# Feed-forward schedule of the transformer layers: expansion and contraction reordered by half, with the previous group's finishing work and the next layer's keys moved between the halves

A Trainium2 kernel in raw Bass, reviewed for correctness before it was run.

## The reference

~~~python
import numpy as np
import jax
import jax.numpy as jnp
def _softmax(x, axis=-1):
    return jax.nn.softmax(x, axis=axis)
def _gelu(x):
    return jax.nn.gelu(x, approximate=True)
def _silu(x):
    return jax.nn.silu(x)
def _sigmoid(x):
    return jax.nn.sigmoid(x)
def _layernorm(x, axis=-1, eps=1e-05):
    m = jnp.mean(x, axis=axis, keepdims=True)
    v = jnp.var(x, axis=axis, keepdims=True)
    return (x - m) / jnp.sqrt(v + eps)
def _scatter_add(tgt, idx, src, axis=0):
    return tgt.at[idx].add(src)
def _segment_sum(src, seg, n):
    return jax.ops.segment_sum(src, seg, n)
kernel_name = 'mk_gnn_resnorm_d2_gnn_r32_e14e48'
def setup_inputs(seed: int=0):
    np.random.seed(seed)
    _w = jnp.asarray
    def _rec_inputs():
        import jax
        import jax.numpy as jnp
        _gk = jax.random.key(seed)
        x = -0.0005121 + 1.001 * jax.random.normal(jax.random.fold_in(_gk, 1), (3125, 64), jnp.float32)
        src = jax.random.randint(jax.random.fold_in(_gk, 2), (100000,), 0, 3125, jnp.int32)
        dst = jnp.minimum((3125 * jax.random.uniform(jax.random.fold_in(_gk, 3), (100000,)) ** 2.0).astype(jnp.int32), 99999)
        _o = jnp.argsort(dst, stable=True)
        src = src[_o]
        dst = dst[_o]
        edge_attr_3 = 0.000669165 + 0.999965 * jax.random.normal(jax.random.fold_in(_gk, 11), (100000, 3), jnp.float32)
        edge_weight1 = jax.random.uniform(jax.random.fold_in(_gk, 13), (100000, 1), jnp.float32, 0.0, 9.99999)
        return (x, src, dst, edge_attr_3, edge_weight1)
    x, src, dst, edge_attr_3, edge_weight1 = _rec_inputs()
    def _L0_gnn_setup():
        import jax, jax.numpy as jnp
        import numpy as np
        N, E, L, HEADS, HID = (50000, 18750, 4, 8, 128)
        IN_C, OUT_C = (64, 64)
        D_HEAD = HID // HEADS
        def _layer_norm(x, g, b, eps=1e-05):
            m = jnp.mean(x, axis=-1, keepdims=True)
            v = jnp.mean((x - m) ** 2, axis=-1, keepdims=True)
            return (x - m) * jax.lax.rsqrt(v + eps) * g + b
        def _transformer_conv(h, src, dst, Wq, bq, Wk, bk, Wv, bv, Ws, bs, Wbeta):
            n, f = h.shape
            q = (h @ Wq.T + bq)[dst].reshape(-1, HEADS, D_HEAD)
            k = (h @ Wk.T + bk)[src].reshape(-1, HEADS, D_HEAD)
            v = (h @ Wv.T + bv)[src].reshape(-1, HEADS, D_HEAD)
            alpha = jnp.sum(q * k, axis=-1) / float(np.sqrt(D_HEAD))
            amax = jax.ops.segment_max(alpha, dst, num_segments=n)
            ex = jnp.exp(alpha - amax[dst])
            denom = jax.ops.segment_sum(ex, dst, num_segments=n)
            a = ex / (denom[dst] + 1e-16)
            out = jax.ops.segment_sum((a[:, :, None] * v).reshape(-1, f), dst, num_segments=n)
            x_r = h @ Ws.T + bs
            beta = jax.nn.sigmoid(jnp.concatenate([out, x_r, out - x_r], axis=-1) @ Wbeta.T)
            return beta * x_r + (1.0 - beta) * out
        def _forward(x, src, dst, Wi, bi, Wq, bq, Wk, bk, Wv, bv, Ws, bs, Wbeta, ln_g, ln_b, W1, b1, W2, b2, Wo, bo):
            h = jax.nn.gelu(x @ Wi.T + bi, approximate=False)
            for i in range(L):
                res = h
                h = _transformer_conv(h, src, dst, Wq[i], bq[i], Wk[i], bk[i], Wv[i], bv[i], Ws[i], bs[i], Wbeta[i])
                h = _layer_norm(h + res, ln_g[i], ln_b[i])
                res = h
                f = jax.nn.gelu(h @ W1[i].T + b1[i], approximate=False) @ W2[i].T + b2[i]
                h = f + res
            return h @ Wo.T + bo
        key = jax.random.key(seed)
        ks = jax.random.split(key, 24)
        rn = lambda k, shp, s=0.05: jax.random.normal(k, shp, jnp.float32) * s
        x = jax.random.normal(ks[0], (N, IN_C), jnp.float32)
        edge_index = jax.random.randint(ks[1], (2, E), 0, N, dtype=jnp.int64)
        return {'x': x, 'edge_index': edge_index, 'Wi': rn(ks[2], (HID, IN_C)), 'bi': jnp.zeros((HID,), jnp.float32), 'Wq': rn(ks[3], (L, HID, HID)), 'bq': jnp.zeros((L, HID), jnp.float32), 'Wk': rn(ks[4], (L, HID, HID)), 'bk': jnp.zeros((L, HID), jnp.float32), 'Wv': rn(ks[5], (L, HID, HID)), 'bv': jnp.zeros((L, HID), jnp.float32), 'Ws': rn(ks[6], (L, HID, HID)), 'bs': jnp.zeros((L, HID), jnp.float32), 'Wbeta': rn(ks[7], (L, 1, 3 * HID)), 'ln_g': jnp.ones((L, HID), jnp.float32), 'ln_b': jnp.zeros((L, HID), jnp.float32), 'W1': rn(ks[8], (L, 4 * HID, HID)), 'b1': jnp.zeros((L, 4 * HID), jnp.float32), 'W2': rn(ks[9], (L, HID, 4 * HID)), 'b2': jnp.zeros((L, HID), jnp.float32), 'Wo': rn(ks[10], (OUT_C, HID)), 'bo': jnp.zeros((OUT_C,), jnp.float32)}
    _L0_gnn_all = _L0_gnn_setup()
    _L0_gnn_in = {k: v for k, v in _L0_gnn_all.items() if k in ('Wi', 'bi', 'Wq', 'bq', 'Wk', 'bk', 'Wv', 'bv', 'Ws', 'bs', 'Wbeta', 'ln_g', 'ln_b', 'W1', 'b1', 'W2', 'b2', 'Wo', 'bo')}
    del _L0_gnn_all
    def _L1_gnn_setup():
        import jax, jax.numpy as jnp
        import numpy as np
        N, E, DIN, DOUT, NB = (50000, 25000, 64, 64, 16)
        MAX_RADIUS = 10.0
        key = jax.random.key(seed)
        ks = jax.random.split(key, 16)
        x = jax.random.normal(ks[0], (N, DIN), dtype=jnp.float32)
        edge_index = jax.random.randint(ks[1], (2, E), 0, N, dtype=jnp.int64)
        edge_vec = jax.random.normal(ks[2], (E, 3), dtype=jnp.float32)
        edge_len = jax.random.uniform(ks[3], (E, 1), dtype=jnp.float32) * MAX_RADIUS
        def lin(k, fan_in, fan_out):
            b = 1.0 / np.sqrt(fan_in)
            kw, kb = jax.random.split(k)
            W = jax.random.uniform(kw, (fan_in, fan_out), minval=-b, maxval=b, dtype=jnp.float32)
            bias = jax.random.uniform(kb, (fan_out,), minval=-b, maxval=b, dtype=jnp.float32)
            return (W, bias)
        mw1, mb1 = lin(ks[4], 2 * DIN + NB, 2 * DOUT)
        mw2, mb2 = lin(ks[5], 2 * DOUT, DOUT)
        uw1, ub1 = lin(ks[6], DIN + DOUT, DOUT)
        uw2, ub2 = lin(ks[7], DOUT, DOUT)
        ln_g = jnp.ones((DOUT,), dtype=jnp.float32)
        ln_b = jnp.zeros((DOUT,), dtype=jnp.float32)
        return {'x': x, 'edge_index': edge_index, 'edge_vec': edge_vec, 'edge_len': edge_len, 'mw1': mw1, 'mb1': mb1, 'mw2': mw2, 'mb2': mb2, 'uw1': uw1, 'ub1': ub1, 'uw2': uw2, 'ub2': ub2, 'ln_g': ln_g, 'ln_b': ln_b}
    _L1_gnn_all = _L1_gnn_setup()
    _L1_gnn_in = {k: v for k, v in _L1_gnn_all.items() if k in ('mw1', 'mb1', 'mw2', 'mb2', 'uw1', 'ub1', 'uw2', 'ub2', 'ln_g', 'ln_b')}
    del _L1_gnn_all
    return {'x': x, 'src': src, 'dst': dst, 'edge_attr_3': edge_attr_3, 'edge_weight1': edge_weight1, 'L0_gnn_Wi': _L0_gnn_in['Wi'], 'L0_gnn_bi': _L0_gnn_in['bi'], 'L0_gnn_Wq': _L0_gnn_in['Wq'], 'L0_gnn_bq': _L0_gnn_in['bq'], 'L0_gnn_Wk': _L0_gnn_in['Wk'], 'L0_gnn_bk': _L0_gnn_in['bk'], 'L0_gnn_Wv': _L0_gnn_in['Wv'], 'L0_gnn_bv': _L0_gnn_in['bv'], 'L0_gnn_Ws': _L0_gnn_in['Ws'], 'L0_gnn_bs': _L0_gnn_in['bs'], 'L0_gnn_Wbeta': _L0_gnn_in['Wbeta'], 'L0_gnn_ln_g': _L0_gnn_in['ln_g'], 'L0_gnn_ln_b': _L0_gnn_in['ln_b'], 'L0_gnn_W1': _L0_gnn_in['W1'], 'L0_gnn_b1': _L0_gnn_in['b1'], 'L0_gnn_W2': _L0_gnn_in['W2'], 'L0_gnn_b2': _L0_gnn_in['b2'], 'L0_gnn_Wo': _L0_gnn_in['Wo'], 'L0_gnn_bo': _L0_gnn_in['bo'], 'L1_gnn_mw1': _L1_gnn_in['mw1'], 'L1_gnn_mb1': _L1_gnn_in['mb1'], 'L1_gnn_mw2': _L1_gnn_in['mw2'], 'L1_gnn_mb2': _L1_gnn_in['mb2'], 'L1_gnn_uw1': _L1_gnn_in['uw1'], 'L1_gnn_ub1': _L1_gnn_in['ub1'], 'L1_gnn_uw2': _L1_gnn_in['uw2'], 'L1_gnn_ub2': _L1_gnn_in['ub2'], 'L1_gnn_ln_g': _L1_gnn_in['ln_g'], 'L1_gnn_ln_b': _L1_gnn_in['ln_b']}
def reference(x, src, dst, edge_attr_3, edge_weight1, L0_gnn_Wi, L0_gnn_bi, L0_gnn_Wq, L0_gnn_bq, L0_gnn_Wk, L0_gnn_bk, L0_gnn_Wv, L0_gnn_bv, L0_gnn_Ws, L0_gnn_bs, L0_gnn_Wbeta, L0_gnn_ln_g, L0_gnn_ln_b, L0_gnn_W1, L0_gnn_b1, L0_gnn_W2, L0_gnn_b2, L0_gnn_Wo, L0_gnn_bo, L1_gnn_mw1, L1_gnn_mb1, L1_gnn_mw2, L1_gnn_mb2, L1_gnn_uw1, L1_gnn_ub1, L1_gnn_uw2, L1_gnn_ub2, L1_gnn_ln_g, L1_gnn_ln_b):
    import jax
    import jax.numpy as jnp
    def _L0_gnn_ref(x, edge_index, Wi, bi, Wq, bq, Wk, bk, Wv, bv, Ws, bs, Wbeta, ln_g, ln_b, W1, b1, W2, b2, Wo, bo):
        import jax, jax.numpy as jnp
        import numpy as np
        N, E, L, HEADS, HID = (50000, 18750, 4, 8, 128)
        IN_C, OUT_C = (64, 64)
        D_HEAD = HID // HEADS
        def _layer_norm(x, g, b, eps=1e-05):
            m = jnp.mean(x, axis=-1, keepdims=True)
            v = jnp.mean((x - m) ** 2, axis=-1, keepdims=True)
            return (x - m) * jax.lax.rsqrt(v + eps) * g + b
        def _transformer_conv(h, src, dst, Wq, bq, Wk, bk, Wv, bv, Ws, bs, Wbeta):
            n, f = h.shape
            q = (h @ Wq.T + bq)[dst].reshape(-1, HEADS, D_HEAD)
            k = (h @ Wk.T + bk)[src].reshape(-1, HEADS, D_HEAD)
            v = (h @ Wv.T + bv)[src].reshape(-1, HEADS, D_HEAD)
            alpha = jnp.sum(q * k, axis=-1) / float(np.sqrt(D_HEAD))
            amax = jax.ops.segment_max(alpha, dst, num_segments=n)
            ex = jnp.exp(alpha - amax[dst])
            denom = jax.ops.segment_sum(ex, dst, num_segments=n)
            a = ex / (denom[dst] + 1e-16)
            out = jax.ops.segment_sum((a[:, :, None] * v).reshape(-1, f), dst, num_segments=n)
            x_r = h @ Ws.T + bs
            beta = jax.nn.sigmoid(jnp.concatenate([out, x_r, out - x_r], axis=-1) @ Wbeta.T)
            return beta * x_r + (1.0 - beta) * out
        def _forward(x, src, dst, Wi, bi, Wq, bq, Wk, bk, Wv, bv, Ws, bs, Wbeta, ln_g, ln_b, W1, b1, W2, b2, Wo, bo):
            h = jax.nn.gelu(x @ Wi.T + bi, approximate=False)
            for i in range(L):
                res = h
                h = _transformer_conv(h, src, dst, Wq[i], bq[i], Wk[i], bk[i], Wv[i], bv[i], Ws[i], bs[i], Wbeta[i])
                h = _layer_norm(h + res, ln_g[i], ln_b[i])
                res = h
                f = jax.nn.gelu(h @ W1[i].T + b1[i], approximate=False) @ W2[i].T + b2[i]
                h = f + res
            return h @ Wo.T + bo
        src, dst = (edge_index[0], edge_index[1])
        return _forward(x, src, dst, Wi, bi, Wq, bq, Wk, bk, Wv, bv, Ws, bs, Wbeta, ln_g, ln_b, W1, b1, W2, b2, Wo, bo)
    def _L1_gnn_ref(x, edge_index, edge_vec, edge_len, mw1, mb1, mw2, mb2, uw1, ub1, uw2, ub2, ln_g, ln_b):
        import jax, jax.numpy as jnp
        import numpy as np
        N, E, DIN, DOUT, NB = (50000, 25000, 64, 64, 16)
        MAX_RADIUS = 10.0
        src, dst = (edge_index[0], edge_index[1])
        dist = edge_len[:, 0]
        centers = jnp.linspace(0.0, MAX_RADIUS, NB)
        width = (centers[1] - centers[0]) * 0.5
        rbf = jnp.exp(-(dist[:, None] - centers) ** 2 / (2.0 * width ** 2))
        msg_in = jnp.concatenate([x[src], x[dst], rbf], axis=-1)
        msg = jax.nn.silu(msg_in @ mw1 + mb1) @ mw2 + mb2
        agg = jax.ops.segment_sum(msg, dst, num_segments=x.shape[0])
        cnt = jax.ops.segment_sum(jnp.ones((dst.shape[0],), dtype=x.dtype), dst, num_segments=x.shape[0])
        agg = agg / jnp.maximum(cnt, 1.0)[:, None]
        upd_in = jnp.concatenate([x, agg], axis=-1)
        out = jax.nn.silu(upd_in @ uw1 + ub1) @ uw2 + ub2
        mu = out.mean(-1, keepdims=True)
        var = ((out - mu) ** 2).mean(-1, keepdims=True)
        out = (out - mu) * jax.lax.rsqrt(var + 1e-05) * ln_g + ln_b
        return out
    edge_index = jnp.stack([src, dst])
    x = _layernorm(x + _L0_gnn_ref(x, edge_index, L0_gnn_Wi, L0_gnn_bi, L0_gnn_Wq, L0_gnn_bq, L0_gnn_Wk, L0_gnn_bk, L0_gnn_Wv, L0_gnn_bv, L0_gnn_Ws, L0_gnn_bs, L0_gnn_Wbeta, L0_gnn_ln_g, L0_gnn_ln_b, L0_gnn_W1, L0_gnn_b1, L0_gnn_W2, L0_gnn_b2, L0_gnn_Wo, L0_gnn_bo), axis=-1)
    x = _layernorm(x + _L1_gnn_ref(x, edge_index, edge_attr_3, edge_weight1, L1_gnn_mw1, L1_gnn_mb1, L1_gnn_mw2, L1_gnn_mb2, L1_gnn_uw1, L1_gnn_ub1, L1_gnn_uw2, L1_gnn_ub2, L1_gnn_ln_g, L1_gnn_ln_b), axis=-1)
    return x
_drawn_inputs = setup_inputs
def setup_inputs(seed=0):
    import zlib
    import numpy as np
    out = dict(_drawn_inputs(seed))
    spreads = {'L0_gnn_bi': (0.0, 0.1),
     'L0_gnn_bq': (0.0, 0.8),
     'L0_gnn_bk': (0.0, 0.8),
     'L0_gnn_bv': (0.0, 0.1),
     'L0_gnn_bs': (0.0, 0.1),
     'L0_gnn_ln_g': (1.0, 0.2),
     'L0_gnn_ln_b': (0.0, 0.1),
     'L0_gnn_b1': (0.0, 0.1),
     'L0_gnn_b2': (0.0, 0.1),
     'L0_gnn_bo': (0.0, 0.1),
     'L1_gnn_ln_g': (1.0, 0.2),
     'L1_gnn_ln_b': (0.0, 0.1)}
    factors = {'edge_weight1': 8.0, 'L0_gnn_Wq': 2.845, 'L0_gnn_Wk': 2.912, 'L1_gnn_mb1': 5.833}
    for name, (base, spread) in spreads.items():
        noise = np.random.default_rng([zlib.crc32(name.encode()), seed]).standard_normal(out[name].shape)
        drawn = base * np.exp(spread * noise) if base else spread * noise
        out[name] = jnp.asarray(drawn.astype(out[name].dtype))
    for name, factor in factors.items():
        out[name] = (out[name] * factor).astype(out[name].dtype)
    return out
~~~

## The kernel before

This version passed the check below.

Parts that the change does not touch are left out, as marked.

~~~python
from contextlib import ExitStack
import numpy as np
import concourse.bass as bass
from concourse import mybir
F32 = mybir.dt.float32
BF16 = mybir.dt.bfloat16
I32 = mybir.dt.int32
ALU = mybir.AluOpType
ACT = mybir.ActivationFunctionType
X = mybir.AxisListType.X
P = 128
N = 3125
E = 100000
L = 4
HEADS, DH = 8, 16
HID = HEADS * DH
NB = -(-N // P)
NPAD = NB * P
TILES = -(-E // P) + 2
PLACES = -(-E // P) + NB - 1
CH = 16
RING = 4
CHUNKS = -(-PLACES // CH)
V = CHUNKS * CH
VC = -(-V // P)
FULL, REM = CHUNKS // RING, CHUNKS % RING
G = 4
NG = CH // G
VW = DH + 1
KVW = HID + HEADS * VW
BW = 5
NI = NB // BW
NT = -(-NB // 4)
GW = BW * P
GA = BW * HEADS * VW
HALF = GW // 2
BIG = 1.0e30
RW = P + 4
SPAN = TILES
HEAD = 512
NEAR = RING
ROUNDS = 4
LAST_PLACES = PLACES - (CHUNKS - 1) * CH
LAST_NG = -(-LAST_PLACES // G)
START = (RING - 1) * NG + 1
NBASIS = 16
STACK = P // NBASIS
QS, BAND = 2 * HID, KVW
# ... lines 49 to 51 left out
XW = 65
FIN_W = P + 64 + XW + 1
ASKED = ((0, 0), (1, 0), (0, 1), (2, 0), (1, 1), (3, 0), (2, 1), (3, 1), (4, 0), (4, 1))
PARTS = ((0, 3), (3, 6), (6, 9), (9, 12), (12, 14), (14, 16))
WITHIN = [m for m, (_, end) in enumerate(PARTS) if end % G]
LAST_PARTS = [m for m, (first, _) in enumerate(PARTS) if first < LAST_PLACES]
LAST_HALVES = -(-LAST_PLACES // (CH // 2))
# ... lines 59 to 61 left out
def build_program(nc, a, out):
    with ExitStack() as ctx:
        def sb(name, shape, dt=F32):
            return ctx.enter_context(nc.sbuf_tensor(name, shape, dt))
        def sem(name):
            return ctx.enter_context(nc.semaphore(name))
        def sems(name, n):
            return [sem(f"{name}{k}") for k in range(n)]
        bank = [ctx.enter_context(nc.psum_tensor(f"bank{k}", [P, 512], F32)) for k in range(8)]
        kv_table = nc.dram_tensor("kv_table", [NPAD, KVW], F32, kind="Internal").ap()
        src_table = nc.dram_tensor("src_table", [NPAD, HID], F32, kind="Internal").ap()
        flat_dst = nc.dram_tensor("flat_dst", [VC * P * P + P], F32, kind="Internal").ap()
        flat_rst = nc.dram_tensor("flat_rst", [2, CH, VC * HEADS, RW], BF16, kind="Internal").ap()
        flat_len = nc.dram_tensor("flat_len", [VC * P * P], F32, kind="Internal").ap()
        flat_rel = nc.dram_tensor("flat_rel", [3, VC * P * P], BF16, kind="Internal").ap()
# ... lines 77 to 266 left out
        def landed(l, i, k, j):
            lost = min(max((j + 1) * G - LAST_PLACES, 0), G) if k == REM - 1 else 0
            short = lost if isinstance(i, int) and i == FULL else 0
            a_pass = G * (FULL + (k < REM)) - lost
            return 16 * a_pass * l + (16 * G * (i + 1) - 16 * short if isinstance(i, int) else 16 * G * i + 16 * G)
        def bc(ap, n):
            return ap.unsqueeze(1).to_broadcast([ap.shape[0], n, ap.shape[1]])
        def bcl(ap, n):
            return ap.unsqueeze(len(ap.shape)).to_broadcast([*ap.shape, n])
        def loaded(c, engine):
            _, values = nc.values_load_multi_w_load_instructions(
                place_blk[0:1, bass.ds(c * CH, CH)], [engine], min_val=0, max_val=NB - 1,
                skip_runtime_bounds_check_because="setup takes the minimum of every place's block and NB - 1, and counts from 0")
            return values
        block = ctx.enter_context(nc.Block())
        @block.sync
        def _(sp):
# ... lines 284 to 312 left out
            def load_layer(l):
                sp.wait_ge(h_new, START + 2 * NI * l)
                sp.dma_start(vec0[:, :], a["vec0"][bass.ds(l, 1), :].to_broadcast([P, VEC0_W])).then_inc(ld_layer, 16)
                sp.dma_start(cols[:, :], a["cols"][bass.ds(l * P, P), :]).then_inc(ld_layer, 16)
                sp.dma_start(w_1[:, :], a["w_1"][bass.ds(l * P, P), :]).then_inc(ld_layer, 16)
                sp.dma_start(w_2[:, :, :].rearrange("p a b -> p (a b)"), a["w_2"][bass.ds(l * P, P), :]).then_inc(ld_layer, 16)
            def store_table(l):
                for i in range(NI):
# ... lines 321 to 378 left out
            stage_first(L)
            sp.wait_ge(h_new, START + 2 * NI * L)
            sp.dma_start(m_1c, a["m_1c"].rearrange("p (q k) -> p q k", q=STACK)).then_inc(ld_basis, 16)
            sp.dma_start(fin, a["fin"]).then_inc(ld_basis, 16)
# ... lines 383 to 402 left out
        def _(pool):
# ... lines 404 to 413 left out
            def gather_chunk(k, turn, l, table, width, places=CH):
# ... lines 415 to 422 left out
                for j in range(groups):
                    if isinstance(turn, int):
                        pool.wait_ge(slot_free[k][j], START + turn)
                    else:
                        pool.wait_ge(slot_free[k][j], START + used[j])
                        pool.reg_add(uses[k][j], uses[k][j], 1)
# ... lines 429 to 453 left out
        def _(act):
            def turned_onehots(g, j, groups=NG):
                act.wait_ge(sq_spread, START + NG * g + j + 1)
                act.wait_ge(q_spread, START + NG * g + max(j - 1, 0))
                act.activation(ohT[:, j % 2, :, :].rearrange("p a b -> p (a b)"), bank[j % 2][:, :], ACT.Relu,
                               bias=miss[:, 0:1], scale=-1.0).then_inc(ohT_made, counts_for(j, groups))
            def onehots(l, g, k, prior, halves):
                act.wait_ge(acc_done, START + CH * (l * CHUNKS + prior))
                for half in range(halves):
                    skipped = 2 - halves if half == halves - 1 else 0
                    for t in range(half * CH // 2, (half + 1) * CH // 2):
                        act.activation(oh[:, k % 2, t, :], iota[:, :], ACT.Abs, bias=rel_e[:, bass.ds((prior + 1) * CH + t, 1)],
                                       scale=-1.0).then_inc(oh_far, 1 + (skipped * CH // 2 if t == (half + 1) * CH // 2 - 1 else 0))
                    tiles = oh[:, k % 2, half * CH // 2:(half + 1) * CH // 2, :]
                    act.wait_ge(oh_far, START + CH * (l * (CHUNKS - 1) + prior) + (half + 1) * CH // 2)
                    act.activation(tiles, tiles, ACT.Relu, bias=1.0, scale=-1.0).then_inc(oh_made, 1 + skipped)
            def attend_step(l, i, k, ahead):
# ... lines 471 to 493 left out
                if ahead:
                    for j in range(2, groups):
                        turned_onehots(g + 1, j, groups)
                    onehots(l, g + 1, k + 1, RING * i + k, LAST_HALVES if is_last(i, k + 1) else 2)
            def load_lengths(c, k):
                act.wait_ge(q_spread, START + NG * (L * CHUNKS + c - 1))
# ... lines 500 to 524 left out
                act.wait_ge(spread_used, START + NG * g + j + 1)
                s = slots[:, k, j * G:(j + 1) * G, HID:2 * HID]
                act.activation(s, s, ACT.Silu).then_inc(silu_done, counts_for(j, groups))
            def deviation(out, width, sums=st[5]):
                return act.activation(out[:, :], sums[:, :], ACT.Sqrt, bias=eps[:, 0:1], scale=1.0 / width)
            def start_rows():
                act.wait_ge(ld_rows, 48)
                for m in range(2 * NI):
                    act.wait_ge(in_ps, START + m + 1)
                    act.activation(hT[m // 2][:, m % 2 * HALF:(m % 2 + 1) * HALF], bank[2 + m % 2][:, 0:HALF], ACT.Gelu,
                                   bias=b_i[:, 0:1]).then_inc(in_act, 1)
            def keep_rows(l):
                for n in range(NT):
                    k = min(4, NB - 4 * n)
                    act.wait_ge(r_ps, START + NT * l + n + 1)
                    act.copy(h[:, 4 * n:4 * n + k, :], bank[n % 2][:, 0:k * P].rearrange("p (b k) -> p b k", b=k))\
                        .then_inc(h_ev, 1)
            def gate(l, i):
                act.wait_ge(act_req, START + NI * l + i + 1)
                act.activation(beta[:, i * BW:(i + 1) * BW], logit[:, 2, i * BW:(i + 1) * BW], ACT.Sigmoid).then_inc(act_ans, 1)
            def deviations(l, i):
                act.wait_ge(sums_ready, START + NI * l + i + 1)
                deviation(st[3], HID).then_inc(deviations_ready, 1)
            def x_deviations(i):
                act.wait_ge(x_sums, START + i + 1)
                deviation(x_dev, 64, st[1]).then_inc(x_devs, 1)
            def normed(l, i):
                r = NI * l + i
                act.wait_ge(h_new, START + 2 * NI * l + 2 * max(i - 1, 0))
                act.wait_ge(t_ps, START + r + 1)
                act.activation(zT[i % 2][:, 0:4 * P], bank[0][:, :], ACT.Identity, bias=cols[:, 5:6],
                               scale=cols[:, 4:5]).then_inc(t_out, 1)
                act.activation(zT[i % 2][:, 4 * P:GW], bank[1][:, 0:P], ACT.Identity, bias=cols[:, 5:6],
                               scale=cols[:, 4:5]).then_inc(t_out, 1)
            def feed(l, i):
                for k in range(8):
                    f, s = k // 2, k % 2
                    act.wait_ge(ffn_ps, START + 8 * (NI * l + i) + k + 1)
                    act.activation(g1[i % 2][:, f, s * HALF:(s + 1) * HALF], bank[2 + k % 2][:, 0:HALF], ACT.Gelu,
                                   bias=cols[:, f:f + 1]).then_inc(ffn_act, 1)
            def turned_x(i):
                act.wait_ge(x_ps, START + i + 1)
                act.copy(xT_flag[:, i * GW:i * GW + 4 * P], bank[0][0:XW, :]).then_inc(x_out, 1)
                act.copy(xT_flag[:, i * GW + 4 * P:(i + 1) * GW], bank[1][0:XW, 0:P]).then_inc(x_out, 1)
            def sources(i):
                act.wait_ge(src_ps, START + i + 1)
                act.copy(kvst[:, i * BW:i * BW + 4, 0:HID], bank[0][:, :].rearrange("p (b k) -> p b k", b=4)).then_inc(pair_s, 1)
                act.copy(kvst[:, i * BW + 4, 0:HID], bank[1][:, 0:HID]).then_inc(pair_s, 1)
            def layer(l, last):
                keep_rows(l)
                for j in range(NG):
                    turned_onehots(l * CHUNKS, j)
                with act.Fori(0, FULL // ROUNDS) as i:
                    for turn in range(ROUNDS):
                        for k in range(RING):
                            attend_step(l, i * ROUNDS + turn, k, True)
                for k in range(REM):
                    attend_step(l, FULL, k, k < REM - 1)
                act.wait_ge(ld_layer, 64 * (l + 1))
                gate(l, 0)
                deviations(l, 0)
                gate(l, 1)
                normed(l, 0)
                feed(l, 0)
                deviations(l, 1)
                gate(l, 2)
                gate(l, 3)
                normed(l, 1)
                feed(l, 1)
                for i in range(2, NI):
                    if last:
                        x_deviations(i - 2)
                    deviations(l, i)
# ... lines 598 to 638 left out
        def _(pe):
            def spread_terms(g, turn, k, j, groups=NG):
                pe.wait_ge(terms_in[k], 16 * (turn + 1))
                pe.wait_ge(ohT_made, START + NG * g + max(j - 1, 0))
                pe.matmul(bank[j % 2][:, :], spread[:, j, :], terms[:, k, :], start=True, stop=True)\
                    .then_inc(sq_spread, counts_for(j, groups))
            def rows(g, k, j, blocks, basis=None, groups=NG):
                pe.wait_ge(ohT_made, START + NG * g + j + 1)
                pe.wait_ge(spread_used, START + NG * g + max(j - 1, 0))
                for t in range(G):
                    o = bank[2 + j % 2][:, t * P:(t + 1) * P]
                    mm = pe.matmul(o, ohT[:, j % 2, t, :], qs[:, blocks[j * G + t], 0:HID],
                                   start=True, stop=basis is None)
                    if basis is not None:
                        q, half = (j * G + t) // (CH // STACK), (j * G + t) % (CH // STACK)
                        mm = pe.matmul(o, rbf[:, k % 2, half, :], m_1c[:, q, :],
                                       start=False, stop=True)
                mm.then_inc(q_spread, counts_for(j, groups))
            def add_up(g, k, j, width, done, base, last=False):
                pe.wait_ge(done, START + NG * base + j + 1)
                pe.wait_ge(oh_made, START + 2 * g + j // 2 + 1)
                parts = LAST_PARTS if last else range(len(PARTS))
                for t in range(j * G, min((j + 1) * G, PARTS[parts[-1]][1])):
                    part = next(m for m in parts if PARTS[m][0] <= t < PARTS[m][1])
                    first, end = PARTS[part]
                    if t == first:
                        pe.wait_ge(acc_done, START + CH * g + (PARTS[part - 2][1] if part > 1 else PARTS[part - 2][1] - CH))
                    o = (t - first) * HEADS * VW
                    mm = pe.matmul(bank[6 + part % 2][:, o:o + width], oh[:, k % 2, t, :], slots[:, k, t, HID:HID + width],
                                   start=True, stop=True)
                    if t % G == G - 1 or (last and t == LAST_PLACES - 1):
                        mm.then_inc(slot_free[k][j], 1)
                    elif t == end - 1:
                        mm.then_inc(part_ps, len(WITHIN) if last else 1)
            def block_numbers(c):
                return loaded(c, mybir.EngineType.PE)
# ... lines 675 to 679 left out
            def turn_ends(g):
# ... lines 681 to 683 left out
                for m, col in enumerate((fwd[:, P - 1:P], rcol[:, 0:1], bwd[:, 0:1], rcol[:, 1:2])):
                    mm = pe.transpose(bank[5][0:1, m * P:(m + 1) * P], col, ident[:, :])
                mm.then_inc(rows_turned, 1)
            def attend_step(l, i, k, ahead):
                c = RING * i + k
# ... lines 689 to 705 left out
                pe.matmul(bank[5][:, 8:16], oh[:, k % 2, 0, :], shift[:, :], start=True, stop=True)\
                    .then_inc(shift_spread, 1)
                if ahead and groups > 2:
                    spread_terms(n, turn_n, kn, 2, groups)
                pe.wait_ge(ex_done, START + g + 1)
# ... lines 711 to 713 left out
                add_up(g, k, 0, HEADS * VW, w_done, g, last)
                if ahead and groups > 2:
                    spread_terms(n, turn_n, kn, 3, groups)
                    rows(n, kn, 2, blocks, groups=groups)
                add_up(g, k, 1, HEADS * VW, w_done, g, last)
                if last:
                    return
                if ahead and groups > 2:
                    rows(n, kn, 3, blocks, groups=groups)
                add_up(g, k, 2, HEADS * VW, w_done, g)
# ... lines 724 to 734 left out
            def message_step(i, k, ahead):
# ... lines 736 to 740 left out
                    blocks = block_numbers(c + 1)
                    spread_terms(n, turn_n, kn, 0, groups)
                    spread_terms(n, turn_n, kn, 1, groups)
                add_up(g, k, 0, HID + 1, silu_done, c, last)
                add_up(g, k, 1, HID + 1, silu_done, c, last)
                if last:
                    return
                if ahead:
                    pe.wait_ge(rbf_done, START + c + 2)
                    for j in range(2):
                        rows(n, kn, j, blocks, c, groups)
                        if j + 2 < groups:
                            spread_terms(n, turn_n, kn, j + 2, groups)
                for j in (2, 3):
                    add_up(g, k, j, HID + 1, silu_done, c)
                    if ahead and j < groups:
                        rows(n, kn, j, blocks, c, groups)
            pe.wait_ge(su_count, 1)
            pe.matmul(bank[7][:, 0:NB + 1], all_ones, below, start=True, stop=True)
            pe.matmul(bank[7][0:NB + 1, 32:33], below, all_ones[:, 0:1], start=True, stop=True).then_inc(su_count, 1)
            pe.wait_ge(su_count, 3)
            pe.matmul(bank[5][0:NB + 1, 0:HEAD], chosen, su_f[:, 0:HEAD], start=True, stop=True)
            pe.matmul(bank[6][0:NB + 1, 0:SPAN - HEAD], chosen, su_f[:, HEAD:SPAN], start=True, stop=True).then_inc(su_count, 1)
            pe.wait_ge(su_count, 5)
            pe.matmul(bank[7][:, 64:64 + NB + 1], all_ones[0:NB + 1, :], diagonal[0:NB + 1, :], start=True, stop=True).then_inc(su_count, 1)
            pe.wait_ge(ld_rows, 48)
            def start_rows():
                for m in range(2 * NI):
                    pe.wait_ge(in_act, START + max(m - 1, 0))
                    pe.matmul(bank[2 + m % 2][:, 0:HALF], w_i[:, :], xT[:, m * HALF:(m + 1) * HALF],
                              start=True, stop=True).then_inc(in_ps, 1)
            def keys(l, i):
                pe.wait_ge(ld_kv, 32 * (l + 1))
                for b in range(BW):
                    m = BW * i + b
                    pe.wait_ge(a_ev, START + NB * l + max(m - 1, 0))
                    pe.matmul(bank[4 + m % 2 * 3][:, 0:BAND], hT[i][:, b * P:(b + 1) * P], w_kv[:, :], start=True, stop=True).then_inc(a_ps, 1)
            def queries(l):
                pe.wait_ge(ld_q, 32 * (l + 1))
                pe.wait_ge(a_ev, START + NB * (l + 1))
                for b in range(NB):
                    pe.wait_ge(q_ev, START + NB * l + max(b - 1, 0))
                    rows_b = hT[b // BW][:, b % BW * P:(b % BW + 1) * P]
                    pe.matmul(bank[6 + b % 2][:, 0:QS], rows_b, w_qs[:, :], start=True, stop=True).then_inc(s_ps, 1)
                    n = b // 4
                    if b % 4 == 0:
                        pe.wait_ge(h_ev, START + NT * l + max(n - 1, 0))
                    mm = pe.transpose(bank[n % 2][:, b % 4 * P:(b % 4 + 1) * P], rows_b, ident[:, :])
                    if b % 4 == 3 or b == NB - 1:
                        mm.then_inc(r_ps, 1)
            def turn_rows(l, i, last):
                r = NI * l + i
                pe.wait_ge(t_in, START + r + 1)
                pe.wait_ge(t_out, START + 2 * r)
                if last and i > 2:
                    pe.wait_ge(pair_s, START + 2 * (i - 2))
                for b in range(BW):
                    mm = pe.transpose(bank[b // 4][:, (b % 4) * P:(b % 4 + 1) * P], tsrc[:, b, :], ident[:, :])
                mm.then_inc(t_ps, 1)
            def expand(l, i):
                r = NI * l + i
                pe.wait_ge(t_out, START + 2 * r + 2)
                for k in range(8):
                    f, s = k // 2, k % 2
                    pe.wait_ge(ffn_act, START + 8 * NI * l + max(8 * i + k - 1, 0))
                    pe.matmul(bank[2 + k % 2][:, 0:HALF], w_1[:, f * HID:(f + 1) * HID],
                              zT[i % 2][:, s * HALF:(s + 1) * HALF], start=True, stop=True).then_inc(ffn_ps, 1)
            def contract(l, i, between=None):
                r = NI * l + i
                for s in range(2):
                    pe.wait_ge(h_new, START + 2 * r)
                    for f in range(4):
                        pe.wait_ge(ffn_act, START + 8 * r + 2 * f + s + 1)
                        mm = pe.matmul(bank[5 + s][:, 0:HALF], w_2[:, f, :], g1[i % 2][:, f, s * HALF:(s + 1) * HALF],
                                       start=(f == 0), stop=(f == 3))
                        if s == 1 and f == 1 and between is not None:
                            between()
                    mm.then_inc(f2_ps, 1)
            def outputs(i):
                pe.wait_ge(h_new, START + 2 * NI * (L - 1) + 2 * i + 2)
                pe.wait_ge(pair_q, START + 2 * max(i - 1, 0))
                for b in range(BW):
                    mm = pe.matmul(bank[4][:, b * 64:(b + 1) * 64], hT[i][:, b * P:(b + 1) * P], w_o[:, :],
                                   start=True, stop=True)
                mm.then_inc(wo_ps, 1)
            def turn_x(i):
                pe.wait_ge(x_new, START + i + 1)
                pe.wait_ge(t_out, START + 2 * NI * (L - 1) + 2 * min(i + 3, NI))
                pe.wait_ge(pair_s, START + 2 * i)
                for b in range(BW):
                    mm = pe.transpose(bank[b // 4][0:XW, (b % 4) * P:(b % 4 + 1) * P], xn[:, i * BW + b, :], ident[:, :])
                mm.then_inc(x_ps, 1)
            def pairs(i):
                pe.wait_ge(x_out, START + 2 * i + 2)
                for b in range(BW):
                    mm = pe.matmul(bank[b // 4][:, b % 4 * P:(b % 4 + 1) * P], xT[:, (i * BW + b) * P:(i * BW + b + 1) * P], m_1[:, 0:HID],
                                   start=True, stop=True)
                mm.then_inc(src_ps, 1)
                pe.wait_ge(pair_q, START + 2 * i)
                pe.wait_ge(wo_ev, START + min(i + 2, NI))
                for b in range(BW):
                    mm = pe.matmul(bank[7 if b < 4 else 4][:, b % 4 * P:(b % 4 + 1) * P], xT[:, (i * BW + b) * P:(i * BW + b + 1) * P],
                                   m_1[:, HID:2 * HID], start=True, stop=True)
                mm.then_inc(dst_ps, 1)
            def finish_group(l, i, last):
                if not last:
                    pe.wait_ge(h_new, START + 2 * NI * l + 2 * i + 2)
                    keys(l + 1, i)
                    return
                if i > 0:
                    turn_x(i - 1)
                outputs(i)
                if i > 0:
                    pairs(i - 1)
            def layer(l, last):
                queries(l)
                blocks = block_numbers(0)
                pe.wait_ge(h_ev, START + NT * (l + 1))
                front(l * CHUNKS, turn_of(l, 0, 0), 0, blocks)
                turn_alpha(l * CHUNKS)
                turn_ends(l * CHUNKS)
                with pe.Fori(0, FULL) as i:
                    for k in range(RING):
                        attend_step(l, i, k, True)
                for k in range(REM):
                    attend_step(l, FULL, k, k < REM - 1)
                pe.wait_ge(ld_layer, 64 * (l + 1))
                turn_rows(l, 0, last)
                expand(l, 0)
                contract(l, 0, lambda: turn_rows(l, 1, last))
                expand(l, 1)
                for i in range(1, NI):
                    finish_group(l, i - 1, last)
                    if i + 1 < NI:
                        contract(l, i, lambda: turn_rows(l, i + 1, last))
                        expand(l, i + 1)
                    else:
                        contract(l, i)
                finish_group(l, NI - 1, last)
                if last:
                    turn_x(NI - 1)
                    pairs(NI - 1)
            LAST = L - 1
            start_rows()
            pe.wait_ge(su_idx, 1)
            for c in range(VC):
                mm = pe.transpose(bank[5 if c < 4 else 0][0:1, c % 4 * P:(c % 4 + 1) * P], vt[:, 3, c:c + 1], ident[:, :])
            mm.then_inc(su_blk, 1)
            for i in range(NI):
                pe.wait_ge(in_act, START + 2 * i + 2)
                keys(0, i)
            for n, rows_x in enumerate([r_src, r_rel]):
                pe.wait_ge(su_turn, n + 1)
                for c in range(VC):
                    k = n * VC + c
                    if k >= 2:
                        pe.wait_ge(su_taken, k - 1)
                    pe.transpose(bank[2 + k % 2][:, 0:P], rows_x[:, c, :], ident[:, :]).then_inc(su_turned, 1)
            pe.wait_ge(su_taken, 2 * VC)
            pe.wait_ge(su_blocks, 1)
            pe.wait_ge(ld_const, 16 * 9)
            with pe.Fori(0, LAST) as l:
                layer(l, False)
            layer(LAST, True)
            blocks = block_numbers(0)
            pe.wait_ge(ld_basis, 32)
            pe.matmul(bank[5][:, 0:64], m_2T, u_1b, start=True, stop=True)
            pe.matmul(bank[5][0:XW, 64:P], mb2_rows, u_1b, start=True, stop=True).then_inc(composed, 1)
            pe.wait_ge(rbf_done, START + 1)
            front(L * CHUNKS, turn_of(L, 0, 0), 0, blocks, 0)
            with pe.Fori(0, FULL) as i:
                for k in range(RING):
                    message_step(i, k, True)
            for k in range(REM):
                message_step(FULL, k, k < REM - 1)
            def turn_means(i):
                pe.wait_ge(mean_ready, START + i + 1)
                pe.wait_ge(mean_out, START + 2 * i)
                for b in range(BW):
                    mm = pe.transpose(bank[b // 4][:, b % 4 * P:(b % 4 + 1) * P], mean[i][:, b, :], ident[:, :])
                mm.then_inc(mean_ps, 1)
            def span(i, part):
                return slice(i * GW + 4 * P, (i + 1) * GW) if part else slice(i * GW, i * GW + 4 * P)
            def hidden_ps(i, part):
                return bank[2 + part + i % 2 * 4][0:64, 0:(BW - 4) * P if part else 4 * P]
            def hide_x(i):
                pe.wait_ge(hid_act, START + 2 * max(i - 1, 0))
                for part in range(2):
                    pe.matmul(hidden_ps(i, part), u_1[:, :], xT_flag[:, span(i, part)], start=True, stop=False)
            def hide_mean(i):
                pe.wait_ge(mean_out, START + 2 * i + 2)
                for part in range(2):
                    mm = pe.matmul(hidden_ps(i, part), m_2u, meanT[i][:, span(0, part)], start=False, stop=True)
                mm.then_inc(hid_ps, 1)
            def emit(i):
                pe.wait_ge(hid_act, START + 2 * i + 2)
                pe.wait_ge(y_ev, START + max(i - 1, 0))
                for b in range(BW):
                    mm = pe.matmul(bank[5 - i % 2][:, b * 64:(b + 1) * 64], hidden[i][:, b * P:(b + 1) * P], u_2[:, :],
                                   start=True, stop=True)
                mm.then_inc(y_ps, 1)
            pe.wait_ge(composed_kept, START + 1)
            hide_x(0)
# ... lines 944 to 952 left out
        def _(dve):
# ... lines 954 to 979 left out
            rp = row[:, 1, :]
            dve.tensor_scalar(full_rows, bank[7][0:NB + 1, 32:33], -1.0, 0.0, ALU.add, ALU.max)
            step(dve.tensor_scalar(row[:, 0, :], bank[7][:, 0:NB + 1], -1.0, 0.0, ALU.add, ALU.max))
            dve.tensor_scalar(chosen, row[:, 0, :], place[:, 0:1], None, ALU.is_equal).then_inc(su_count, 1)
            dve.wait_ge(su_count, 4)
# ... lines 985 to 1016 left out
            def onehots(g, k, c, half, halves=2):
                H = CH // 2
                dve.tensor_tensor(oh[:, k % 2, half * H:(half + 1) * H, :], bc(count[:, :], H),
                                  bcl(rel_e[:, bass.ds(c * CH + half * H, H)], P), ALU.is_equal)\
                    .then_inc(oh_made, 2 - half if half == halves - 1 else 1)
            def add_place(g, l, i, k, t, blocks, width):
                part = next(m for m in range(len(PARTS)) if PARTS[m][0] <= t < PARTS[m][1])
                first, end = PARTS[part]
                last = is_last(i, k)
                if t == first and (end % G == 0 or (last and end == LAST_PLACES)):
                    j = (end - 1) // G
                    dve.wait_ge(slot_free[k][j], START + turn_of(l, i, k, j) + 1)
# ... lines 1029 to 1032 left out
                dve.tensor_tensor(a_t, a_t, bank[6 + part % 2][:, o:o + width], ALU.add)\
                    .then_inc(acc_done, CH - t if last and t == LAST_PLACES - 1 else 1)
            def add_part(g, l, i, k, part, blocks, width):
                for t in range(*PARTS[part]):
# ... lines 1037 to 1051 left out
            def first_scans(g, c):
# ... lines 1053 to 1055 left out
                aT = bank[4][:, 0:P]
                dve.tensor_tensor_scan(fwd[:, :], rst[:, c, :], aT, -BIG, op0=ALU.add, op1=ALU.max).then_inc(fwd_one, 1)
                dve.wait_ge(rcol_done, START + g + 1)
                dve.tensor_tensor_scan(bwd[:, ::-1], rst_b[:, c, :], aT[:, ::-1], -BIG, op0=ALU.add, op1=ALU.max)\
                    .then_inc(bwd_one, 1)
                dve.tensor_copy(f_in[:, 0, :, 0:1], f_out[:, :, CH:CH + 1]).then_inc(carry_set, 1)
            def carries(g, c):
# ... lines 1063 to 1066 left out
                dve.tensor_tensor_scan(f_out[:, :, :].rearrange("p h t -> p (h t)"),
                                       f_in[:, 1, :, :].rearrange("p h t -> p (h t)"),
                                       f_in[:, 0, :, :].rearrange("p h t -> p (h t)"), -BIG, op0=ALU.add, op1=ALU.max)\
                    .then_inc(f_done, 1)
                dve.wait_ge(rows_copied, START + 2 * g + 2)
                dve.tensor_tensor_scan(b_out[:, :, :].rearrange("p h t -> p (h t)")[:, ::-1],
                                       b_in[:, 1, :, :].rearrange("p h t -> p (h t)")[:, ::-1],
                                       b_in[:, 0, :, :].rearrange("p h t -> p (h t)")[:, ::-1], -BIG,
                                       op0=ALU.add, op1=ALU.max).then_inc(b_done, 1)
                dve.wait_ge(f_done, START + g + 1)
                dve.wait_ge(b_done, START + g + 1)
# ... lines 1078 to 1083 left out
            def attend_step(l, i, k, ahead):
# ... lines 1085 to 1091 left out
                dve.wait_ge(cols_copied, START + g + 1)
                dve.tensor_tensor_scan(fwd[:, :], R, aT, icol[:, 0:1], op0=ALU.add, op1=ALU.max).then_inc(fwd_two, 1)
                dve.wait_ge(bwd_one, START + g + 1)
                dve.tensor_tensor_scan(bwd[:, ::-1], Rb, aT[:, ::-1], icol[:, 1:2], op0=ALU.add, op1=ALU.max)\
                    .then_inc(bwd_two, 1)
                dve.wait_ge(fwd_two, START + g + 1)
                dve.wait_ge(bwd_two, START + g + 1)
                dve.tensor_tensor(fwd[:, :], fwd[:, :], bwd[:, :], ALU.max).then_inc(max_done, 1)
                dve.wait_ge(max_done, START + g + 1)
                dve.tensor_tensor(bwd[:, :], aT, fwd[:, :], ALU.subtract).then_inc(arg_done, 1)
# ... lines 1102 to 1132 left out
                add(3)
                if ahead and groups_n > 2:
                    multiply(n, l, i_n, kn, 2)
                add(4)
                if ahead and groups_n > 2:
                    sum_heads(n, kn, 2)
                add(5)
                if ahead and groups_n > 2:
                    multiply(n, l, i_n, kn, 3)
                add(6)
                if ahead and groups_n > 2:
                    sum_heads(n, kn, 3)
                add(7, 8)
# ... lines 1146 to 1158 left out
            def message_step(i, k, ahead):
# ... lines 1160 to 1170 left out
                if ahead > 1:
                    dve.wait_ge(slot_free[k][1], START + turn_of(L, i, k, 1) + 1)
                    onehots(n + 1, k, c + 2, 0, LAST_HALVES if is_last(i, k + 2) else 2)
                if ahead:
                    messages(n, i_n, kn, 0)
# ... lines 1176 to 1256 left out
            def add_feed_forward(l, i):
                r = NI * l + i
                for s in range(2):
                    half = slice(s * HALF, (s + 1) * HALF)
                    dve.wait_ge(f2_ps, START + 2 * r + s + 1)
                    dve.scalar_tensor_tensor(out=hT[i][:, half], in0=bank[5 + s][:, 0:HALF], scalar=cols[:, 6:7],
                                             in1=zT[i % 2][:, half], op0=ALU.add, op1=ALU.add).then_inc(h_new, 1)
            def new_x(i, step):
                y, z = t2[:, :, 0:64], t2[:, :, 64:128]
# ... lines 1266 to 1279 left out
            def destinations(i):
# ... lines 1281 to 1284 left out
                dve.tensor_tensor(qs[:, i * BW + 4, 0:HID], bank[4][:, 0:HID], bias, ALU.add).then_inc(pair_q, 1)
            def finish_group(l, i, step, last):
                if not last:
                    projected_keys(l + 1, i)
# ... lines 1289 to 1332 left out
            K_BEGIN = 1 + NI
            K_LAYER, K_LAST = 1 + 10 * NI, 6 * NI
# ... lines 1335 to 1459 left out
RBF_WIDTH = (10.0 / (NBASIS - 1)) * 0.5
RBF_SCALE = -1.0 / (2.0 * RBF_WIDTH ** 2)
def lay_out(inp):
# ... lines 1463 to 1473 left out
    T = lambda w: w.transpose(0, 2, 1)
# ... lines 1475 to 1491 left out
    a["fin"] = np.concatenate([m["mw2"].T, m["uw1"][64:128], np.tile(m["mb2"][:, None], (1, XW)), m["ub1"][:, None]], 1)
# ... lines 1493 to 1497 left out
    a["iota"] = np.tile(np.arange(P, dtype=np.float32), (P, 1))
# ... lines 1499 to 1506 left out
    a["centers"] = np.tile(-np.linspace(0.0, 10.0, NBASIS, dtype=np.float32), STACK)[:, None]
    return {k: np.ascontiguousarray(v) for k, v in a.items()}
def kernel(**inputs):
# ... lines 1510 to 1514 left out
    aps = {k: nc.dram_tensor(f"in_{k}", v.shape, mybir.dt.from_np(v.dtype), kind="ExternalInput").ap() for k, v in laid.items()}
    out = nc.dram_tensor("out_0", (N, 64), F32, kind="ExternalOutput").ap()
# ... lines 1517 to 1520 left out
~~~

## The change

The feed-forward of each 640-row group is walked half by half instead of feature block by feature block, so that the contraction of half 0 can run while half 1 is still being expanded. `feed_forward` issues four expansions, then the previous group's finishing work, then alternates expansions of half 1 with contractions of half 0, and ends with half 1 and the next group's transposes. The next layer's keys start as soon as half 0 of the new rows exists, and wait for the second half only at block 2, the first block that reaches into it. The aim is fewer idle gaps on the tensor engine.

~~~diff
--- before.py
+++ after.py
@@ -557,9 +557,9 @@
                 act.activation(zT[i % 2][:, 4 * P:GW], bank[1][:, 0:P], ACT.Identity, bias=cols[:, 5:6],
                                scale=cols[:, 4:5]).then_inc(t_out, 1)
             def feed(l, i):
                 for k in range(8):
-                    f, s = k // 2, k % 2
+                    s, f = k // 4, k % 4
                     act.wait_ge(ffn_ps, START + 8 * (NI * l + i) + k + 1)
                     act.activation(g1[i % 2][:, f, s * HALF:(s + 1) * HALF], bank[2 + k % 2][:, 0:HALF], ACT.Gelu,
                                    bias=cols[:, f:f + 1]).then_inc(ffn_act, 1)
             def turned_x(i):
@@ -773,8 +773,10 @@
                 pe.wait_ge(ld_kv, 32 * (l + 1))
                 for b in range(BW):
                     m = BW * i + b
                     pe.wait_ge(a_ev, START + NB * l + max(m - 1, 0))
+                    if b == 2:
+                        pe.wait_ge(h_new, START + 2 * NI * l + 2 * i + 2 - 2 * NI)
                     pe.matmul(bank[4 + m % 2 * 3][:, 0:BAND], hT[i][:, b * P:(b + 1) * P], w_kv[:, :], start=True, stop=True).then_inc(a_ps, 1)
             def queries(l):
                 pe.wait_ge(ld_q, 32 * (l + 1))
                 pe.wait_ge(a_ev, START + NB * (l + 1))
@@ -796,27 +798,34 @@
                     pe.wait_ge(pair_s, START + 2 * (i - 2))
                 for b in range(BW):
                     mm = pe.transpose(bank[b // 4][:, (b % 4) * P:(b % 4 + 1) * P], tsrc[:, b, :], ident[:, :])
                 mm.then_inc(t_ps, 1)
-            def expand(l, i):
+            def expand(l, i, s, f):
+                k = 4 * s + f
+                pe.wait_ge(t_out, START + 2 * (NI * l + i) + 2)
+                pe.wait_ge(ffn_act, START + 8 * NI * l + max(8 * i + k - 1, 0))
+                pe.matmul(bank[2 + k % 2][:, 0:HALF], w_1[:, f * HID:(f + 1) * HID],
+                          zT[i % 2][:, s * HALF:(s + 1) * HALF], start=True, stop=True).then_inc(ffn_ps, 1)
+            def contract(l, i, s, f):
                 r = NI * l + i
-                pe.wait_ge(t_out, START + 2 * r + 2)
-                for k in range(8):
-                    f, s = k // 2, k % 2
-                    pe.wait_ge(ffn_act, START + 8 * NI * l + max(8 * i + k - 1, 0))
-                    pe.matmul(bank[2 + k % 2][:, 0:HALF], w_1[:, f * HID:(f + 1) * HID],
-                              zT[i % 2][:, s * HALF:(s + 1) * HALF], start=True, stop=True).then_inc(ffn_ps, 1)
-            def contract(l, i, between=None):
-                r = NI * l + i
-                for s in range(2):
-                    pe.wait_ge(h_new, START + 2 * r)
-                    for f in range(4):
-                        pe.wait_ge(ffn_act, START + 8 * r + 2 * f + s + 1)
-                        mm = pe.matmul(bank[5 + s][:, 0:HALF], w_2[:, f, :], g1[i % 2][:, f, s * HALF:(s + 1) * HALF],
-                                       start=(f == 0), stop=(f == 3))
-                        if s == 1 and f == 1 and between is not None:
-                            between()
+                pe.wait_ge(h_new, START + 2 * r)
+                pe.wait_ge(ffn_act, START + 8 * r + 4 * s + f + 1)
+                mm = pe.matmul(bank[5 + s][:, 0:HALF], w_2[:, f, :], g1[i % 2][:, f, s * HALF:(s + 1) * HALF],
+                               start=(f == 0), stop=(f == 3))
+                if f == 3:
                     mm.then_inc(f2_ps, 1)
+            def feed_forward(l, i, last):
+                for f in range(4):
+                    expand(l, i, 0, f)
+                if i > 0:
+                    finish_group(l, i - 1, last)
+                for f in range(4):
+                    expand(l, i, 1, f)
+                    contract(l, i, 0, f)
+                for f in range(4):
+                    contract(l, i, 1, f)
+                    if f == 1 and i + 1 < NI:
+                        turn_rows(l, i + 1, last)
             def outputs(i):
                 pe.wait_ge(h_new, START + 2 * NI * (L - 1) + 2 * i + 2)
                 pe.wait_ge(pair_q, START + 2 * max(i - 1, 0))
                 for b in range(BW):
@@ -843,9 +852,9 @@
                                    m_1[:, HID:2 * HID], start=True, stop=True)
                 mm.then_inc(dst_ps, 1)
             def finish_group(l, i, last):
                 if not last:
-                    pe.wait_ge(h_new, START + 2 * NI * l + 2 * i + 2)
+                    pe.wait_ge(h_new, START + 2 * NI * l + 2 * i + 1)
                     keys(l + 1, i)
                     return
                 if i > 0:
                     turn_x(i - 1)
@@ -865,18 +874,10 @@
                 for k in range(REM):
                     attend_step(l, FULL, k, k < REM - 1)
                 pe.wait_ge(ld_layer, 64 * (l + 1))
                 turn_rows(l, 0, last)
-                expand(l, 0)
-                contract(l, 0, lambda: turn_rows(l, 1, last))
-                expand(l, 1)
-                for i in range(1, NI):
-                    finish_group(l, i - 1, last)
-                    if i + 1 < NI:
-                        contract(l, i, lambda: turn_rows(l, i + 1, last))
-                        expand(l, i + 1)
-                    else:
-                        contract(l, i)
+                for i in range(NI):
+                    feed_forward(l, i, last)
                 finish_group(l, NI - 1, last)
                 if last:
                     turn_x(NI - 1)
                     pairs(NI - 1)
~~~

## The check

The check is the build for the chip, then a run in the instruction-level simulator with its race detector on. The run must end, and the outputs must be finite and agree with the reference within bounds. The ways it can end:

A. it passes
B. a data race: two accesses to the same memory (SBUF, PSUM or DRAM) that nothing orders, a PSUM bank conflict among them
C. a semaphore race: a wait that different increments can meet, or an increment or clear that is not ordered with a wait and can change what the wait sees
D. deadlock or hang: instructions wait on each other for ever, whether the build finds the cycle, the simulator stops, or the run times out
E. NaN or inf turns up in an output or on the way
F. wrong values: finite, but they differ from the reference by more than the check allows
G. a read of memory that was never written or still holds another tile's data, or an access out of bounds
H. the build refuses the kernel: no space, an operand or instruction that the hardware rules do not allow, or a check of the builder such as low-precision accumulation
I. the chip stops the program with an error

## The review, before the run

**Greatest risk: engine order in the last layer.** `finish_group(l, i - 1, last)` now sits between the four half-0 expansions of group i and its four half-1 expansions. With `last` true it calls `turn_x`, `outputs` and `pairs`, and `pairs` waits on ScalarE: `pe.wait_ge(x_out, START + 2 * i + 2)`. Of the code shown, only `turned_x` raises `x_out`.

The ScalarE loop body that calls `turned_x` is not shown, but the old version fixes its place.
- Old PE order was expand(2) in full, then `finish_group(1)` = `turn_x(0)`, `outputs(1)`, `pairs(0)`.
- Expansion k=2 of group 2 waits for `ffn_act` at 8·2+1 within the layer, which is the first activation of `feed(l, 2)`. Expansion 7 needs six of them.
- `turned_x(0)` waits for `x_ps`, which `turn_x(0)` raises only after those expansions.
- `feed` is one unbroken loop of eight activations. The old version ran to its end, so ScalarE must run all of `feed(l, 2)` before `turned_x(0)`.

New order, l=3, i=2, r=17:
- PE issues expansions k=0..3, so `ffn_ps` reaches START+8·17+4 = START+140.
- PE runs `turn_x(0)` and `outputs(1)`. It then stops in `pairs(0)` at `x_out` ≥ START+2.
- ScalarE finishes k=0..3 of `feed(3, 2)` and stops at k=4 on `ffn_ps` ≥ START+141.
- That increment belongs to `expand(l, 2, 1, 0)`, which stands after `finish_group` on PE. `turned_x(0)` stands after `feed` on ScalarE.

Each engine waits for the other. No other code shown raises `ffn_ps` or `x_out`, so the cycle does not depend on timing. `finish_group(0)` in group 1 escapes because it calls only `outputs(0)`.

**The same place in layers 0 to 2.** `keys(l + 1, i - 1)` now runs before half 1 is expanded and waits for `a_ev` from VectorE. If VectorE reaches `projected_keys` only after work that needs `deviations(l, i + 1)`, which ScalarE runs after `feed(l, i)`, the same cycle closes earlier. The VectorE order is not shown, so this stays open; it would be the same kind of failure.

**Checked and found safe.**
- `feed` and `expand` agree: k = 4s+f on both sides, bank 2+k%2, with the bias column and `w_1` columns chosen by f. Eight increments of `ffn_ps` and `ffn_act` per group are unchanged.
- `contract` waits for `ffn_act` ≥ START+8r+4s+f+1, exactly activation k=4s+f of that group.
- Banks 2 and 3: expansion k waits for activation k−2 (`8 * i + k - 1`), so neither bank is overwritten before it is read.
- Banks 5 and 6: `pe.wait_ge(h_new, START + 2 * r)` means VectorE has drained both halves of the previous group. The two accumulation groups are in different banks, each with `start=(f == 0)`, so interleaving with banks 2 and 3 cannot clear their bits.
- `g1[i % 2]`: contractions of group i−2 precede the expansions of group i on PE. The Trainium skill's page "TensorE: Matmul & The Clock Gate" says matmuls complete in program order.
- `zT[i % 2]`: `normed` still waits for `h_new` of group i−2, and PE has finished that group's expansions before the transposes of group i.
- `f2_ps`: one increment per half at f==3, in order s=0, s=1, as `add_feed_forward` expects.
- Early keys: blocks 0 and 1 cover columns 0–255 of a 320-column half, and block 2 is the first to cross. Its wait, with l+1 passed in, is START+2·NI·l+2i+2, the full group. In `keys(0, i)` it is at most START.
- `turn_rows(i + 1)` keeps its place after the second contraction of half 1, with its `t_in`, `t_out` and `pair_s` waits.
- Shapes, dtypes and numerics do not change; each half sums f=0..3 in the same order.

**Least trusted:** `finish_group` inside `feed_forward` when `last` is true.

Chances: A 4%, B 2%, C 2%, D 89%, E 0.5%, F 1%, G 0.5%, H 0.5%, I 0.5%.
Forecast: D.

## The result

The version deadlocked.

~~~text
DeadlockException: Deadlock detected!
simulate(): machine quiescent with 39 timeline(s) still parked — deadlock:
  core 0 I-13140: parked on DeviceAcquire { device: Engine { engine: PE, component: WAIT_STAGE }, role: OTHER, parts: DeviceParts { mask: 65535, mode: 0 } }
  core 0 I-13140: parked on SemWait { wait: SyncWait { sync_type: semaphore, id: 144, ant_name: Some("x_out"), wait_mode: sem_ge_imm, wait_value: Some(15), wait_reg: None }, receive_overhead_ns: 29 }
  core 0 I-13141: parked on DeviceAcquire { device: Engine { engine: PE, component: WAIT_STAGE }, role: OTHER, parts: DeviceParts { mask: 65535, mode: 0 } }
  core 0 I-13142: parked on DeviceAcquire { device: Engine { engine: PE, component: WAIT_STAGE }, role: OTHER, parts: DeviceParts { mask: 65535, mode: 0 } }
  core 0 I-13143: parked on DeviceAcquire { device: Engine { engine: PE, component: WAIT_STAGE }, role: OTHER, parts: DeviceParts { mask: 65535, mode: 0 } }
  core 0 I-13144: parked on DeviceAcquire { device: Engine { engine: PE, component: WAIT_STAGE }, role: OTHER, parts: DeviceParts { mask: 65535, mode: 0 } }
  core 0 I-13146: parked on DeviceAcquire { device: Engine { engine: PE, component: WAIT_STAGE }, role: OTHER, parts: DeviceParts { mask: 65535, mode: 0 } }
  core 0 I-28217: parked on SemWait { wait: SyncWait { sync_type: semaphore, id: 142, ant_name: Some("x_devs"), wait_mode: sem_ge_imm, wait_value: Some(15), wait_reg: None }, receive_overhead_ns: 7 }
  core 0 I-28219: parked on DeviceAcquire { device: Engine { engine: DVE, component: WAIT_STAGE }, role: OTHER, parts: DeviceParts { mask: 65535, mode: 0 } }
  core 0 I-28221: parked on DeviceAcquire { device: Engine { engine: DVE, component: WAIT_STAGE }, role: OTHER, parts: DeviceParts { mask: 65535, mode: 0 } }
  core 0 I-30046: parked on SemWait { wait: SyncWait { sync_type: semaphore, id: 169, ant_name: Some("tab_out"), wait_mode: sem_ge_imm, wait_value: Some(400), wait_reg: None }, receive_overhead_ns: 8 }
  core 0 I-32194: parked on DeviceAcquire { device: Engine { engine: Activation, component: WAIT_STAGE }, role: OTHER, parts: DeviceParts { mask: 65535, mode: 0 } }
  core 0 I-32195: parked on DeviceAcquire { device: Engine { engine: Activation, component: WAIT_STAGE }, role: OTHER, parts: DeviceParts { mask: 65535, mode: 0 } }
  core 0 I-464: parked on SemWait { wait: SyncWait { sync_type: semaphore, id: 166, ant_name: Some("h_new"), wait_mode: sem_ge_imm, wait_value: Some(53), wait_reg: None }, receive_overhead_ns: 0 }
[cut]
~~~

## The repair

A later version passed the same check. Against the failing version:

~~~diff
--- before.py
+++ after.py
@@ -810,23 +810,25 @@
                 pe.wait_ge(h_new, START + 2 * r)
                 pe.wait_ge(ffn_act, START + 8 * r + 4 * s + f + 1)
                 mm = pe.matmul(bank[5 + s][:, 0:HALF], w_2[:, f, :], g1[i % 2][:, f, s * HALF:(s + 1) * HALF],
                                start=(f == 0), stop=(f == 3))
                 if f == 3:
                     mm.then_inc(f2_ps, 1)
             def feed_forward(l, i, last):
                 for f in range(4):
                     expand(l, i, 0, f)
-                if i > 0:
+                if i > 0 and not last:
                     finish_group(l, i - 1, last)
                 for f in range(4):
                     expand(l, i, 1, f)
                     contract(l, i, 0, f)
+                if i > 0 and last:
+                    finish_group(l, i - 1, last)
                 for f in range(4):
                     contract(l, i, 1, f)
                     if f == 1 and i + 1 < NI:
                         turn_rows(l, i + 1, last)
             def outputs(i):
                 pe.wait_ge(h_new, START + 2 * NI * (L - 1) + 2 * i + 2)
                 pe.wait_ge(pair_q, START + 2 * max(i - 1, 0))
                 for b in range(BW):
                     mm = pe.matmul(bank[4][:, b * 64:(b + 1) * 64], hT[i][:, b * P:(b + 1) * P], w_o[:, :],
~~~

## Which parts matter

Each of these was run through the same check:

- only the part of the repair at lines 819 to 819 (from `if i > 0:`) of the failing version: deadlocked, as before
- only the part of the repair at lines 824 to 824 (from `for f in range(4):`) of the failing version: failed with a data race ("PsumBankConflict: PSUM bank conflict (core 0): PE WRITE(bank4) and the earlier DVE READ(bank4) both use PSUM bank 4, partitions 0-31, and nothing orders them: the earlier instruction is DVE instruction #9418 and engine PE is only synchronized with DVE instructions through #9403. Two engines may not access one 2048-byte PSUM bank within the same 32-partition quadrant at the same time, reads included and whether or not their bytes overlap (here partitions 0-127 on DVE and 0-127 on PE): the bank is one single-ported RAM per partition and the hardware does n")

## Why

The fault is the place of `finish_group(l, i - 1, last)` in `feed_forward` when `last` is true. It stands after the four half-0 expansions of group i and before the four half-1 expansions. In the last layer it calls `turn_x`, `outputs` and `pairs`, and `pairs` waits for ScalarE.

The constants are NB = 25, NI = 5 and START = 3·4 + 1 = 13. The message shows PE parked on `x_out` with wait value 15. From `pe.wait_ge(x_out, START + 2 * i + 2)`, 15 is i = 0, so this is `pairs(0)`. With `last` true it is called from `finish_group(3, 1, True)`, which `feed_forward` runs for group 2.

Code order on the two engines, for l = 3 and i = 2:

- PE: `expand(l, 2, 0, f)` for f = 0..3, then `turn_x(0)`, `outputs(1)`, `pairs(0)`, then `expand(l, 2, 1, f)`.
- ScalarE: all of `feed(3, 2)`, then `turned_x(0)`, the only code shown that raises `x_out`. The call is left out. The passing version ran `turn_x(0)` after all of `expand` for group 2, and expansion 7 there needed six activations of `feed(3, 2)`, so `turned_x(0)` must follow that unbroken loop.

After four expansions `ffn_ps` is START + 8·17 + 4 = 153. The fifth activation of `feed(3, 2)` waits for START + 141 = 154. That increment belongs to the first half-1 expansion, which PE issues only after `pairs(0)`. So PE waits for `turned_x(0)`, which stands behind `feed(3, 2)`, and `feed(3, 2)` waits for an expansion that stands behind `pairs(0)`.

Two other entries fit. `x_devs` 15 is START + 2, which `x_deviations(1)` raises, and ScalarE calls that at the head of its trip i = 3. `h_new` 53 is START + 2·NI·L, a wait for the whole last layer.

The repair has two edits that together are one move. `if i > 0 and not last:` removes the last-layer call from the old place. `if i > 0 and last:` makes it again after all eight expansions and the half-0 contractions. `ffn_ps` then reaches START + 144 before `pairs(0)`, `feed(3, 2)` can end, and `turned_x(0)` follows. This cures the cycle.

The runs of parts show that neither edit stands alone. With only the first, the last layer never finishes groups 0 to 3, and the run deadlocked. Its message is not shown, but PE then lacks `outputs` for those groups and never issues `pairs(0)`, so that deadlock is not the same one. With only the second, the last-layer call is made twice, and the run failed with a race on bank 4. By the code, the second `outputs(0)` in group 1 writes bank 4 behind waits on `h_new` and `pair_q` that are already met, so nothing orders it after VectorE's read of the first. That race comes before group 2 could deadlock.

The new order in `feed`, `expand` and `contract`, the relaxed `h_new` wait in `finish_group` and the extra wait in `keys` are not themselves at fault. They stay in the version that passed, as does the early `finish_group` in layers 0 to 2.

The evidence does not settle ScalarE's own semaphore wait, which is not among the printed lines. It also does not show which engine or line of code the `tab_out` 400 wait of I-30046 belongs to.

## On a chip

It would do harm: the cycle follows from program order on two engines and from semaphore counts, so no timing breaks it. The Trainium skill's page "Debugging Trainium Hangs" lists an unsatisfiable set of semaphore waits as a cause of kernel hangs, so a chip would hang until the execution timeout; no chip run is shown.

## The review in hindsight

The review was right, and the tool's `x_out` wait value 15 is the START+2 it computed for `pairs(0)`. The deciding step was placing the hidden `turned_x(0)` on ScalarE by what the passing version required: "Old PE order was expand(2) in full, then `finish_group(1)`". It then set `ffn_ps` START+140 against the needed START+141. It also saw why group 1 escapes, since `finish_group(0)` calls only `outputs(0)`.

It left open whether layers 0 to 2 close the same kind of cycle through `keys` and `a_ev`. The repaired version keeps that early call and passes, so they do not. That doubt was marked as open because the VectorE order is left out, and it did not change the forecast, so there is no real flaw to name.

## What to carry to other kernels

When work is moved between the two halves of a loop that another engine runs as one unbroken loop, check whether the moved work waits on that engine. If its answer stands after the loop there, the rest of the producing loop must come before the wait. Follow every branch of a shared helper: here the `last` branch deadlocked while the other branch could stay at the early place. Where a call is moved by two conditions, both must change together, because one alone either drops the work or does it twice.
